# A change to a kernel

A Trainium2 kernel in raw Bass. Each change is traced through the code before it is run; then its result is given, and at the end why.

## The inputs

From the reference program:

~~~python
kernel_name = 'mk_early_fusion_d1_tok_img512_r4_073b1d'
~~~

The reference program's inputs, by name, type and shape:

~~~text
x: float32 [16, 3, 176, 208]
txt: float32 [16, 128, 128]
L0_tok_W: float32 [128, 768]
L0_tok_b: float32 [128]
L0_tok_cls_token: float32 [1, 1, 128]
L0_tok_pos_emb: float32 [1, 144, 1]
L0_attn_in_w: float32 [512, 128]
L0_attn_in_b: float32 [512]
L0_attn_conv_w: float32 [256, 1, 4]
L0_attn_conv_b: float32 [256]
L0_attn_xp_w: float32 [288, 256]
L0_attn_xp_b: float32 [288]
L0_attn_dt_w: float32 [256, 256]
L0_attn_dt_b: float32 [256]
L0_attn_A_log: float32 [256, 16]
L0_attn_D_skip: float32 [256]
L0_attn_out_w: float32 [128, 256]
L0_attn_out_b: float32 [128]
L0_attn_ln_g: float32 [128]
L0_attn_ln_b: float32 [128]
L0_ffn_Wr: float32 [128, 8]
L0_ffn_W1: float32 [8, 128, 512]
L0_ffn_b1: float32 [8, 512]
L0_ffn_W2: float32 [8, 512, 128]
L0_ffn_b2: float32 [8, 128]
~~~

## The kernel

This version passes the check below. Parts that the changes do not touch are left out, as marked.

~~~python
from contextlib import ExitStack
import concourse.bass as bass
from concourse import mybir
ALU = mybir.AluOpType
ACT = mybir.ActivationFunctionType
AX = mybir.AxisListType
F32 = mybir.dt.float32
BF16 = mybir.dt.bfloat16
I32 = mybir.dt.int32
P = 128
B = 16
NPATCH = 143
# ... lines 13 to 52 left out
def pipelined(eng, *steps):
    lag = max(g for _, g in steps)
    start = lag + 2 + lag % 2
    def turn(i):
        for body, g in steps:
            if 0 <= i - g < B:
                body(i - g, (i - g) % 2)
    for i in range(start):
        turn(i)
    with eng.Fori(start // 2, B // 2) as k:
        for p in range(2):
            for body, g in steps:
                body(k * 2 + (p - g), (p - g) % 2)
    for i in range(B, B + lag):
        turn(i)
def unrolled(eng, *steps):
    for i in range(B + max(g for _, g in steps)):
        for body, g in steps:
            if 0 <= i - g < B:
                body(i - g, (i - g) % 2)
def freed(eng, sem, b, back, per=1):
    if not isinstance(b, int):
        eng.wait_ge(sem, b * per + (1 - back) * per)
    elif b >= back:
        eng.wait_ge(sem, min(b + 1 - back, B) * per)
def nothing(*_):
    pass
def build_program(nc, patches, txt, tokw, tok_rows, tok_cols, vecs, inw, convw, xpw, xprow, xpb, dtw, alog, outw, wr,
# ... lines 81 to 88 left out
    with ExitStack() as ctx:
# ... lines 90 to 93 left out
        psum = ctx.enter_context(nc.psum_tensor("psum", [P, 8 * 512], F32))
        bank = [psum[:, i * 512:(i + 1) * 512] for i in range(8)]
# ... lines 96 to 98 left out
        xn = sb("xn", [P, B, T])
        xs = sb("xs", [P, B, NH, T])
        dt = sb("dt", [P, B, NH, T])
        dtx = sb("dtx", [P, B, NH, T])
        vec = sb("vec", [P, NV])
        nvec = sb("nvec", [P, 2 * NH])
        ident = sb("ident", [P, P])
        tri = sb("tri", [P, P])
        meanm = sb("meanm", [P, P])
        xpb_s = sb("xpb_s", [32, 1])
        xhalf = sb("xhalf", [32, 1])
        xph = sb("xph", [32, 1])
        series_at = sb("series_at", [P, 1])
        out_mean = sb("out_mean", [P, NH])
        outb_c = sb("outb_c", [P, 1])
        lane = sb("lane", [P, 2], BF16)
        inw_s = sb("inw_s", [P, 2 * NH * P])
        xpw_s = sb("xpw_s", [P, NH, 32])
        xprow_s = sb("xprow_s", [P, NH, NH * P])
        wdt = sb("wdt", [P, NH, NH * P])
        dt_bias = sb("dt_bias", [P, NH])
        dtw_s = sb("dtw_s", [P, NH, NH * P])
        outw_s = sb("outw_s", [P, NH, P])
        convw_s = sb("convw_s", [P, NH * KC])
        negA = sb("negA", [P, NH, NS])
        wr_s = sb("wr_s", [P, E])
        group = sb("group", [P, P])
        below = sb("below", [P, P])
        steps = sb("steps", [P, NSTEP, WAYS - 1], I32)
        lowx = sb("lowx", [P, P], BF16)
        def view(arr, off, *shape, rows=P, dtype=F32):
            size = 1
            for d in shape:
                size *= d
            v = arr[0:rows, off:off + (size if dtype != BF16 else size // 2)]
            if dtype != F32:
                v = v.bitcast(dtype)
            names = "abcd"[:len(shape)]
            return v if len(shape) == 1 else v.rearrange(
                f"p ({' '.join(names)}) -> p {' '.join(names)}", **dict(zip(names, shape)))
        hT = view(work, 0, B, T)
        oT = dt[:, :, :, :].rearrange("p b h t -> p (b h t)")[:, 0:B * T].rearrange("p (b t) -> p b t", b=B)
        class Scratch:
            def __init__(self, off=B * T):
                self.off = off
            def take(self, *shape, **kw):
                size = 1
                for d in shape:
                    size *= d
                v = view(work, self.off, *shape, **kw)
                self.off += size if kw.get("dtype") != BF16 else size // 2
                assert self.off <= WORK, self.off
                return v
            def two(self, *shape, **kw):
                return [self.take(*shape, **kw) for _ in range(2)]
        def row(arr, b):
            return arr[:, bass.ds(b, 1), :].rearrange("p o t -> p (o t)")
        def both(arr, b):
            return arr[:, bass.ds(b, 1), :, :].rearrange("p o h t -> p (o h) t")
        stage_done = [sem(f"stage{k}_done") for k in range(3)]
        def fence(eng, k):
            eng.drain().then_inc(stage_done[k], 1)
            eng.wait_ge(stage_done[k], 4)
        passed = sem("passed")
        def apart(eng):
            eng.sem_inc(passed, 1)
        block = ctx.enter_context(nc.Block())
        class Norm:
            def __init__(self, name, src, dst, src_ok, m, centred=None):
                self.src, self.dst, self.src_ok, self.turn = src, dst, src_ok, (self, 1)
                self.mean, self.cent, self.sq, self.var, self.log, self.rstd, self.out = (
                    sem(f"{name}_{n}") for n in ("mean", "cent", "sq", "var", "log", "rstd", "out"))
                self.cent = centred or self.cent
                self.sqb, self.logb, self.rsb = m.two(T), m.two(T), m.two(T)
            def pe_mean(self, b, s):
                pe = nc.tensor
                pe.wait_ge(self.src_ok, b + 1)
                freed(pe, self.cent, b, 1)
                pe.matmul(bank[5][:, 0:T], meanm[:, :], row(self.src, b), start=True, stop=True).then_inc(self.mean, 1)
            def pe_var(self, b, s):
# ... lines 179 to 184 stand in the diff
                act.wait_ge(self.cent, b + 1)
                freed(act, self.var, b, 2)
                act.activation(self.sqb[s], row(self.dst, b), ACT.Square).then_inc(self.sq, 1)
            def act_log(self, b, s):
                act = nc.scalar
                act.wait_ge(self.var, b + 1)
                freed(act, self.rstd, b, 2)
                act.activation(self.logb[s], bank[6][:, 0:T], ACT.Ln, bias=vec[:, V_EPS:V_EPS + 1]).then_inc(
                    self.log, 1)
            def act_exp(self, b, s):
                act = nc.scalar
                act.wait_ge(self.log, b + 1)
                freed(act, self.out, b, 2)
                act.activation(self.rsb[s], self.logb[s], ACT.Exp, scale=-0.5).then_inc(self.rstd, 1)
            def dve_center(self, b, s):
                dve = nc.vector
# ... lines 201 to 206 stand in the diff
                dve.tensor_tensor(row(self.dst, b), row(self.dst, b), self.rsb[s], ALU.mult).then_inc(self.out, 1)
        (consts_in, late_in, tok_mm, tok_ev, in_mm, in_ev, conv_tap, conv_ok, c_exp, c_log, c_sig, x_ok, pads_ok,
         nvec_ok, negA_exp, negA_ok, h_saved) = (
            sem(n) for n in ("consts_in", "late_in", "tok_mm", "tok_ev", "in_mm", "in_ev", "conv_tap", "conv_ok",
                             "c_exp", "c_log", "c_sig", "x_ok", "pads_ok", "nvec_ok", "negA_exp", "negA_ok",
                             "h_saved"))
        batch_in = [sem(f"batch_in{s}") for s in range(2)]
        m = Scratch()
        pat = [view(first, i * KT * TI, KT, TI) for i in range(2)]
        tokw_s = view(first, 2 * KT * TI, KT, P)
        dlog = [view(first, 2 * KT * TI + KT * P + i * NH * T, NH, T) for i in range(2)]
        tokr_s = m.take(P, rows=3)
        tokc_s = m.take(TI, rows=3)
        xpad = m.two(NH, T + KC - 1)
        norm_in = Norm("norm_in", hT, xn, tok_ev, m)
        EARLY = [(vec[:, :], vecs), (tokw_s, tokw), (tokr_s, tok_rows), (tokc_s, tok_cols), (meanm[:, :], mean_c),
                 (inw_s[:, :], inw), (convw_s[:, :], convw)]
        LATE = [(ident[:, :], ident_c), (xpw_s[:, :, :], xpw), (xprow_s[:, :, :], xprow), (xpb_s[:, :], xpb),
                (dtw_s[:, :, :], dtw), (negA[:, :, :], alog), (outw_s[:, :, :], outw), (wr_s[:, :], wr),
                (lane[:, :], place_c[:, 0:2]), (group[:, :], group_c), (below[:, :], below_c),
                (steps[:, :, :], steps_c), (lowx[:, :], iota_c)]
        (w_mm, w_ev, bias_ok, xp_mm, bcf_ev, dt_mm, dt_abs, dt_exp, dt_log, dt_relu, dt_ser, dt_mask, dt_sel, dt_ok,
         dtx_ok, xph_ok, tap_ok, ser_ok, fold_ok) = (sem(n) for n in (
             "w_mm", "w_ev", "bias_ok", "xp_mm", "bcf_ev", "dt_mm", "dt_abs", "dt_exp", "dt_log", "dt_relu",
             "dt_ser", "dt_mask", "dt_sel", "dt_ok", "dtx_ok", "xph_ok", "tap_ok",
             "ser_ok", "fold_ok"))
        bc_kept = [sem(f"bc_kept{s}") for s in range(2)]
        dt_kept = sem("dt_kept")
        drel = m.two(NH, T)
        dser, dmask = m.two(NH, T), m.take(NH, T, dtype=I32)
        bcf = [view(work, WORK - (2 - i) * T, T, rows=32) for i in range(2)]
        def steps_pe(pe):
            def setup():
                pe.wait_ge(late_in, 16 * len(LATE))
                for a in range(NH):
                    for k in range(NH):
                        mm = nc.tensor.matmul(bank[(4, 7)[a]][:, 0:NH * P], xprow_s[:, k, a * P:(a + 1) * P],
                                              dtw_s[:, k, :], start=(k == 0), stop=(k == NH - 1))
                    mm.then_inc(w_mm, 1)
                for h in range(NH):
                    for k in range(NH):
                        mm = nc.tensor.matmul(bank[1][:, h:h + 1], dtw_s[:, k, h * P:(h + 1) * P],
                                              vec[:, V_DTIN + k:V_DTIN + k + 1], start=(k == 0), stop=(k == NH - 1))
                mm = nc.tensor.matmul(bank[1][:, NH:NH + 1], meanm[:, :], vec[:, V_OUTB:V_OUTB + 1], start=True,
                                      stop=True)
                mm.then_inc(w_mm, 1)
                pe.wait_ge(w_ev, NH)
                pe.wait_ge(bias_ok, 2)
                pe.wait_ge(fold_ok, 1)
            def rows(b, s):
                freed(pe, bcf_ev, b, 1)
                apart(pe)
                for k in range(NH):
                    mm = nc.tensor.matmul(bank[1][0:32, 0:T], xpw_s[:, k, :], both(xs, b)[:, k, :],
                                          start=(k == 0), stop=(k == NH - 1))
                mm.then_inc(xp_mm, 1)
            def steps(b, s):
                if isinstance(b, int) and b == 0:
                    setup()
                pe.wait_ge(x_ok, b + 1)
                freed(pe, dt_relu, b, 1, NH)
                for h in range(NH):
                    for k in range(NH):
                        mm = nc.tensor.matmul(bank[(4, 7)[h]][:, 0:T], wdt[:, k, h * P:(h + 1) * P],
                                              both(xs, b)[:, k, :], start=(k == 0), stop=(k == NH - 1))
                mm.then_inc(dt_mm, 1)
            return steps, rows
        def steps_act(act):
            def setup(b, s):
                if not (isinstance(b, int) and b == 0):
                    return
                act.wait_ge(late_in, 16 * len(LATE))
                nc.scalar.activation(negA[:, :, :], negA[:, :, :], ACT.Exp).then_inc(negA_exp, 1)
                for a in range(NH):
                    act.wait_ge(w_mm, a + 1)
                    nc.scalar.copy(wdt[:, a, :], bank[(4, 7)[a]][:, 0:NH * P]).then_inc(w_ev, 1)
                act.wait_ge(bias_ok, 2)
                act.wait_ge(xph_ok, 3)
            def sp_a(b, s):
                act.wait_ge(dt_mm, b + 1)
# ... lines 287 to 295 left out
            def sp_l(b, s):
                act.wait_ge(dt_exp, b + 1)
                freed(act, dt_ok, b, 2)
                apart(act)
                nc.scalar.activation(dlog[s], both(dt, b), ACT.Ln, bias=1.0).then_inc(dt_log, 1)
            def rows(b, s):
                act.wait_ge(xp_mm, b + 1)
                if not (isinstance(b, int) and b < 2):
# ... lines 304 to 306 left out
            def sp_q(b, s):
                act.wait_ge(dt_exp, b + 1)
                freed(act, dt_sel, b, 2)
# ... lines 310 to 313 left out
        def steps_dve(dve):
            def setup(b, s):
                if not (isinstance(b, int) and b == 0):
# ... lines 317 to 338 left out
            def relu(b, s):
                dve.wait_ge(dt_abs, b + 1)
                freed(dve, dt_ok, b, 2)
# ... lines 342 to 344 left out
            def small(b, s):
                freed(dve, dt_sel, b, 1)
# ... lines 347 to 396 left out
        def start_pe(pe):
            pe.wait_ge(consts_in, 16 * len(EARLY))
            def tok(b, s):
                freed(pe, tok_ev, b, 1)
# ... lines 401 to 406 left out
            def inproj(b, s):
                pe.wait_ge(norm_in.out, b + 1)
                freed(pe, in_ev, b, 1)
                for h in range(NH):
                    mm = nc.tensor.matmul(bank[2 + h][:, 0:T],
                                          inw_s[:, h * P:(h + 1) * P], row(xn, b), start=True, stop=True)
                mm.then_inc(in_mm, 1)
            steps, rows = steps_pe(pe)
            pipelined(pe, (norm_in.pe_mean, 1), (tok, 0), (inproj, 3), (norm_in.pe_var, 1), (steps, 6), (rows, 6))
        def start_act(act):
            for dst, src in EARLY:
                act.dma_start(dst, src).then_inc(consts_in, 16)
# ... lines 419 to 421 left out
            def evict(b, s):
                act.wait_ge(tok_mm, b + 1)
                nc.scalar.copy(row(hT, b)[:, 0:TI], bank[0][:, 0:TI]).then_inc(tok_ev, 1)
            def pad(b, s):
                act.wait_ge(in_mm, b + 1)
                freed(act, conv_ok, b, 2)
# ... lines 428 to 451 left out
            pipelined(act, (c_e, 5), (tap, 4), (norm_in.act_square, 1), (c_l, 5), (evict, 0), (c_s, 5), (pad, 3),
                      (norm_in.act_log, 1), (norm_in.act_exp, 1), (setup, 6), (sp_a, 6), (rows, 6), (sp_e, 6), (sp_l, 6), (sp_q, 6))
        def start_dve(dve):
# ... lines 455 to 476 left out
            pipelined(dve, (relu, 7), (norm_in.dve_scale, 3), (small, 7), (norm_in.dve_center, 1),
                      (series, 7), (conv, 4), (total, 7), (silu, 5), (times_x, 7), (setup, 6))
        def start_pool(pool):
            for dst, src in LATE:
                pool.dma_start(dst, src).then_inc(late_in, 16)
# ... lines 482 to 510 left out
        S = {n: sem(f"scan_{n}") for n in ("clip", "src", "out", "logsum", "inp", "state", "decay", "gate", "ltail",
# ... lines 512 to 522 left out
        def until(eng, name, value):
            if not isinstance(value, int) or value > 0:
                eng.wait_ge(S[name], value)
        class Head:
# ... lines 527 to 541 left out
            def row(self, rows):
                return rows[:, self.n * B * HEAD:(self.n + 1) * B * HEAD].rearrange(
                    "p (b o t) -> p b o t", b=B, o=1).to_broadcast([P, B, NH, HEAD])
# ... lines 545 to 558 left out
        class First(Rest):
# ... lines 560 to 564 left out
            def row(self, rows):
                g, j = self.i // 2, self.i % 2
                at = g // 2 * (NS // 2 * B * HEAD) + (g % 2 * 2 + j) * 2 * REST
                return rows[:, at:at + 2 * REST].rearrange("p (b o t) -> p b o t", b=2, o=1).to_broadcast(
                    [P, 2, NH, REST])
# ... lines 570 to 581 left out
        class Pack(Rest):
            def __init__(self, k, g, clips, chunk, w):
# ... lines 584 to 586 left out
                self.last = isinstance(k, int) and k == K_LOOP - 1
# ... lines 588 to 648 left out
        def scan_pe(pe):
# ... lines 650 to 706 left out
            for x in tiles():
# ... lines 708 to 713 left out
                (add_head if x.k < K_FIRST else add_first if isinstance(x, First) else add_pack)(x)
# ... lines 715 to 721 left out
        def scan_act(act):
# ... lines 723 to 728 left out
            def gate(x):
# ... lines 730 to 732 left out
                nc.scalar.activation(x.body(psG), x.body(s_L[x.L]), ACT.Tanh, scale=0.5,
                                     bias=vec[:, V_LE:V_LE + 1]).then_inc(S["gate"], 1)
# ... lines 735 to 764 left out
            def put(x, part):
                if isinstance(x, First):
                    put_first(x, part)
                elif isinstance(x, Pack):
# ... lines 769 to 773 left out
            gate(X[0])
            log_tail(X[0])
            for k in range(K_LOOP):
# ... lines 777 to 781 left out
                if k + 1 < K_LOOP and k + 1 >= K_FIRST:
                    state_pads(X[k + 1], X[k - 3].used, 16 if isinstance(X[k + 1], Pack) else None)
                if k >= 2 and isinstance(X[k - 2], Pack):
                    put(X[k - 2], 1)
                if k + 1 < K_LOOP:
                    gate(X[k + 1])
# ... lines 788 to 791 left out
                if k and isinstance(X[k - 1], First):
# ... lines 793 to 795 left out
            def slot(s):
# ... lines 797 to 799 left out
                gate(Y[0])
                for i in range(QUAD):
                    decay(Y[i])
                    if i + 1 < QUAD:
                        state_pads(Y[i + 1], Y[i + 1].used - 16, mine)
                        gate(Y[i + 1])
# ... lines 806 to 811 left out
        def scan_dve(dve):
# ... lines 813 to 829 left out
            def clip(x, mine=None, filled=None):
                until(dve, "decay", x.k)
                if isinstance(x, Pack):
# ... lines 833 to 838 left out
                if isinstance(x, First):
# ... lines 840 to 844 left out
            def log_sum(x):
                until(dve, "clip", x.clips)
                until(dve, "gate", x.k - 1)
                if isinstance(x, Head):
                    until(dve, "ltail", x.k - 1)
                elif isinstance(x.k, int) and x.k < K_FIRST + 2:
# ... lines 851 to 853 left out
            def gated(x):
                until(dve, "gate", x.k + 1)
# ... lines 856 to 968 left out
        def scan_pool(pool):
            def source_head(x):
# ... lines 971 to 973 left out
                nc.gpsimd.tensor_tensor(
                    x.flat(s_w[x.w]).rearrange("p (b h t) -> p b h t", h=NH, t=HEAD), dtx[:, :, :, 0:HEAD],
                    x.row(s_rowB), ALU.mult).then_inc(S["src"], 1)
            def source_first(x, used):
                pool.wait_ge(first_in[x.i // 2], 32)
                until(pool, "ysum", used)
                nc.gpsimd.tensor_tensor(x.by_half(s_w[x.w])[:, :, :, 1:], x.both(dtx), x.row(s_rowB),
# ... lines 981 to 987 left out
            def out_head(x):
# ... lines 989 to 991 left out
                nc.gpsimd.tensor_tensor(w, w, x.row(s_rowC), ALU.mult).then_inc(S["out"], 1)
            def out_first(x):
                until(pool, "state", x.k + 1)
                w = x.by_half(s_w[x.w])[:, :, :, 1:]
                nc.gpsimd.tensor_tensor(w, w, x.row(s_rowC), ALU.mult).then_inc(S["out"], 1)
# ... lines 997 to 1012 left out
            def source(k):
                x = X[k]
                if isinstance(x, Head):
                    source_head(x)
                elif isinstance(x, First):
                    source_first(x, X[k - 4].used)
                else:
                    source_pack(x, X[k - 4].used, 32)
            def output(x):
                (out_head if isinstance(x, Head) else out_first if isinstance(x, First) else out_pack)(x)
            def region_read(k):
                until(pool, "clip", X[k].clips)
                until(pool, "src", k + 1)
            source(0)
            for k in range(K_LOOP):
                if k + 1 < K_FIRST:
                    source(k + 1)
                if k:
                    output(X[k - 1])
                if K_FIRST <= k + 1 < K_LOOP:
                    source(k + 1)
                if k == K_FIRST + 2:
                    pool.wait_ge(s_list, LIST_ALL)
                    pool.wait_ge(s_tabbed, 16)
                    pool.wait_ge(dt_kept, 32 * B)
                    gather_mine()
                    region_read(K_FIRST + 1)
                    gather(0)
                if k == K_FIRST + 3:
                    region_read(K_FIRST + 3)
                    gather(1)
                if k == K_FIRST + 5:
                    region_read(K_FIRST + 6)
                    gather(2)
                if k == K_FIRST + 6:
                    until(pool, "out", K_FIRST + 6)
                    gather(3)
            output(X[K_LOOP - 1])
            def slot(s):
                Y = packs(s)
                filled = s * 32 + 64
                pool.wait_ge(s_list, s * LIST_ALL + 2 * LIST_ALL)
                until(pool, "added", s * 16 + 34)
                apart(pool)
                gather_mine()
                for g in range(3):
                    gather(g)
                source_pack(Y[0], Y[0].used - 16, filled)
                for i in range(QUAD):
                    if i + 1 < QUAD:
                        source_pack(Y[i + 1], Y[i + 1].used - 16, filled)
                    if i:
                        out_pack(Y[i - 1])
                    if i == 1:
                        until(pool, "out", Y[0].k + 1)
                        apart(pool)
                        gather(3)
                out_pack(Y[QUAD - 1])
            more_slots(pool, slot)
        (z_mm, z_exp, z_log, z_sig, z_gate, yz_ok, o_mm, o_ok, h2_ok, wr_wide, h_back) = (
            sem(n) for n in ("z_mm", "z_exp", "z_log", "z_sig", "z_gate", "yz_ok", "o_mm", "o_ok", "h2_ok",
                             "wr_wide", "h_back"))
        m = Scratch()
        zsig = m.two(NH, T)
        wr_w = m.take(P + B)
        logit = bank[7][:, 0:T]
        norm1, norm2 = Norm("norm_blk", oT, oT, o_ok, m, o_ok), Norm("norm_moe", hT, xn, h2_ok, m)
        norm1.turn, norm2.turn = (norm2, 2), (norm1, -1)
        def block_pe(pe):
            def z(b, s):
                freed(pe, z_gate, b, 2)
                for h in range(NH):
                    mm = nc.tensor.matmul(bank[2 * s + h][:, 0:T], inw_s[:, (NH + h) * P:(NH + h + 1) * P],
                                          row(xn, b), start=True, stop=True)
                mm.then_inc(z_mm, 1)
            def outproj(b, s):
                pe.wait_ge(yz_ok, b + 1)
                if b == 0:
                    pe.wait_ge(fold_ok, 3 + NH)
                freed(pe, o_ok, b, 1)
                for k in range(NH):
                    mm = nc.tensor.matmul(bank[4][:, 0:T], outw_s[:, k, :], both(dtx, b)[:, k, :],
                                          start=(k == 0), stop=(k == NH - 1))
                mm.then_inc(o_mm, 1)
            def logits(b, s):
                pe.wait_ge(norm2.out, b + 1)
                if b == 0:
# ... lines 1100 to 1106 stand in the diff
                act.wait_ge(z_mm, b + 1)
                freed(act, z_gate, b, 2)
                for h in range(NH):
                    a = nc.scalar.activation(zsig[s][:, h, :], bank[2 * s + h][:, 0:T], ACT.Exp, scale=-1.0,
                                             bias=nvec[:, NH + h:NH + h + 1])
                a.then_inc(z_exp, 1)
            def z_l(b, s):
                act.wait_ge(z_exp, b + 1)
                nc.scalar.activation(zsig[s], zsig[s], ACT.Ln, bias=1.0).then_inc(z_log, 1)
# ... lines 1116 to 1123 stand in the diff
                dve.wait_ge(C["made"], i)
            made(1, nc.vector.tensor_copy(lane_no, lane[:, 0:1]))
            made(2, nc.vector.tensor_scalar(lane_next, lane_no, 1.0, None, ALU.add))
            made(3, nc.vector.tensor_scalar(next_row, lowx[:, :], lane_next, None, ALU.is_equal))
            made(4, nc.vector.tensor_tensor(to_diff, ident[:, :], next_row, ALU.subtract))
            made(5, nc.vector.memset(diff[:, T:T + 1], float(T)))
            for j in range(TPU):
                made(6 + j, nc.vector.tensor_scalar(iota[:, j * P:(j + 1) * P], lowx[:, :], float(j * P), None, ALU.add))
            made(6 + TPU, nc.vector.tensor_scalar(unit_no, lowx[:, 0:UNITS], -float(UNIT), None, ALU.mult))
            made(7 + TPU, nc.vector.tensor_scalar(slot_no, lowx[:, 0:TILES], float(P), None, ALU.mult))
            made(8 + TPU, nc.vector.tensor_scalar(slot_no, slot_no, lane_no, None, ALU.add))
            nc.vector.memset(wr_w, 0.0).then_inc(wr_wide, 1)
            dve.wait_ge(wr_wide, 1)
            nc.vector.tensor_copy(wr_w[:, B:B + P].rearrange("p (e b) -> p e b", b=B)[:, :, 0], wr_s[:, :]).then_inc(
                wr_wide, 1)
            def gate(b, s):
                dve.wait_ge(z_sig, b + 1)
                for h in range(NH):
                    a = nc.vector.scalar_tensor_tensor(both(dtx, b)[:, h, :], bank[2 * s + h][:, 0:T],
                                                       vec[:, V_INB + NH + h:V_INB + NH + h + 1], zsig[s][:, h, :],
                                                       ALU.add, ALU.mult)
                a.then_inc(z_gate, 1)
            def scale_o(b, s):
                dve.wait_ge(norm1.rstd, b + 1)
                nc.vector.scalar_tensor_tensor(row(oT, b), row(oT, b), vec[:, V_LNG:V_LNG + 1], norm1.rsb[s], ALU.mult,
                                               ALU.mult).then_inc(norm1.out, 1)
            def add(b, s):
                if isinstance(b, int) and b == 0:
                    dve.wait_ge(h_back, 16)
                dve.wait_ge(norm1.out, b + 1)
                nc.vector.scalar_tensor_tensor(row(hT, b), row(oT, b), vec[:, V_LNB:V_LNB + 1], row(hT, b), ALU.add,
                                               ALU.add).then_inc(h2_ok, 1)
            def residual(b, s):
# ... lines 1157 to 1169 stand in the diff
        rt_thr, rt_pe, rt_dve, rt_act, probs_mm, probs_cp, probs_in, b2_in, w_in = (
            sem(n) for n in ("rt_thr", "rt_pe", "rt_dve", "rt_act", "probs_mm", "probs_cp", "probs_in",
                             "b2_in", "w_in"))
        C = {n: sem(f"slot_{n}") for n in ("made", "base", "first", "diff", "step", "mm", "count", "idx")}
        lgr = view(bigx, 0, T)
        prob, flag, pick, ones_t = (view(bigx, T * i, T) for i in (1, 2, 3, 4))
        ranks = view(bigx, T * 5, T)
        sm = view(bigx, T * 6, 32)
        smi = sm.bitcast(I32)
        rowe = view(bigx, T * 6 + 32, E, rows=1)
        rowx = view(bigx, T * 6 + 32 + E, P, rows=1)
        C_MAX, C_NEG, C_SUM, C_INV, C_ROOM, C_GT, C_EQ = range(7)
        C_CAND, C_COUNTS, C_THR = 8, 12, 19
        m = Scratch()
        tin = {"x": m.take(UNIT), "h": m.take(UNIT)}
        gath = [m.take(TPU, ROW) for _ in range(3)]
        trow = {"x": gath[1].rearrange("p j c -> p (j c)")[:, 0:UNIT].rearrange("p (j c) -> p j c", c=P),
                "h": gath[2].rearrange("p j c -> p (j c)")[:, 0:UNIT].rearrange("p (j c) -> p j c", c=P)}
        xe = m.two(UNIT)
        probs_t = m.take(KB, B, E)
        reach = m.two(UNIT)
        counted = m.take(T)
        iota = view(first, 0, UNIT)
        next_row, to_diff = (view(first, UNIT + i * P, P) for i in range(2))
        slot_no, found = (view(first, UNIT + 2 * P + i * TILES, TILES) for i in range(2))
        unit_no, unit_base = (view(first, UNIT + 2 * P + 2 * TILES + i * UNITS, UNITS) for i in range(2))
        lane_no, lane_next = (view(first, UNIT + 2 * P + 2 * TILES + 2 * UNITS + i, 1) for i in range(2))
        diff = view(first, UNIT + 2 * P + 2 * TILES + 2 * UNITS + 2, T + 1)
        idx = m.take(TILES, dtype=I32)
        hid = [view(bigx, 2600 + i * FT * UNIT, FT, UNIT) for i in range(2)]
        oute = [view(bigx, 2600 + (2 * FT + i) * UNIT, TPU, P) for i in range(2)]
        b2_s = view(xn[:, :, :].rearrange("p b t -> p (b t)"), 0, E, P)
        w1_s = view(bigd, 0, E, FT * P)
        w2_s = view(bigd, E * FT * P, E, FT * P)
        assert CAP // P == 8 and B * T % UNIT == 256
        def col(c):
            return sm[:, c:c + 1]
        def coli(c):
            return smi[:, c:c + 1]
        NGA = NG + 1
        EARLY_G = 1
        t_cp, t_mm, t_ev, t_st = ({n: sem(f"rows_{w}_{n}") for n in "xh"} for w in ("cp", "mm", "ev", "st"))
        source = {"x": xn[:, :, :].rearrange("p b t -> p (b t)"), "h": work[:, 0:B * T]}
        target = {"x": x_rows, "h": out}
        def group_cp(pool, i, n=UNIT):
            for a in "xh":
                if not (isinstance(i, int) and i == 0):
                    pool.wait_ge(t_mm[a], i)
                    apart(pool)
                nc.gpsimd.tensor_copy(tin[a][:, 0:n], source[a][:, bass.ds(i * UNIT, n)]).then_inc(t_cp[a], 1)
        def group_mm(pe, a, i, n=UNIT):
            pe.wait_ge(t_cp[a], i + 1)
            if not (isinstance(i, int) and i == 0):
                pe.wait_ge(t_ev[a], i)
            bk = bank[2 if a == "x" else 3]
            for j in range(n // P):
                t = nc.tensor.transpose(bk[:, j * P:(j + 1) * P], tin[a][:, j * P:(j + 1) * P], ident[:, :])
            t.then_inc(t_mm[a], 1)
        def group_ev(act, i, n=UNIT):
            for a in "xh":
                act.wait_ge(t_mm[a], i + 1)
                if not (isinstance(i, int) and i == 0):
                    act.wait_ge(t_st[a], 16 * i)
                bk = bank[2 if a == "x" else 3]
                nc.scalar.copy(trow[a][:, 0:n // P, :], bk[:, 0:n].rearrange("p (j c) -> p j c", c=P)).then_inc(
                    t_ev[a], 1)
        def group_store(sp, i, n=UNIT):
            for a in "xh":
                sp.wait_ge(t_ev[a], i + 1)
                sp.dma_start(target[a][bass.ds(i * UNIT, n), 0:P].rearrange("(j p) c -> p j c", p=P),
                             trow[a][:, 0:n // P, :]).then_inc(t_st[a], 16)
        def rows_pool(pool):
            with pool.Fori(0, NG) as i:
                group_cp(pool, i)
            group_cp(pool, NG, B * T - NG * UNIT)
        def rows_sync(sp):
            with sp.Fori(0, NG) as i:
                group_store(sp, i)
            group_store(sp, NG, B * T - NG * UNIT)
        R_BITS = 8
# ... lines 1250 to 1629 left out
~~~

## The check

Each version is built for the chip and then run in the instruction-level simulator with its race detector on. The run must end, and the outputs must be finite and agree with the reference within bounds. A version can fail by a data race, a semaphore race, a deadlock, NaN or inf, wrong values, a read of memory that it has not written, or a refusal by the build. The simulator fills memory that was never written with NaN and refuses most reads of bytes that still belong to an earlier tile.

## Change 1, to the kernel above

~~~diff
--- before.py
+++ after.py
@@ -179,6 +179,8 @@
                 pe = nc.tensor
                 pe.wait_ge(self.sq, b + 1)
                 freed(pe, self.turn[0].log, b, self.turn[1])
+                if isinstance(b, int) and b == B - 1:
+                    freed(pe, self.log, b, 1)
                 pe.matmul(bank[6][:, 0:T], meanm[:, :], self.sqb[s], start=True, stop=True).then_inc(self.var, 1)
             def act_square(self, b, s):
                 act = nc.scalar
@@ -201,6 +203,11 @@
                 dve.wait_ge(self.mean, b + 1)
                 dve.tensor_tensor(row(self.dst, b), row(self.src, b), bank[5][:, 0:T], ALU.subtract).then_inc(
                     self.cent, 1)
+            def dve_square(self, b, s):
+                dve = nc.vector
+                dve.wait_ge(self.cent, b + 1)
+                freed(dve, self.var, b, 2)
+                dve.tensor_tensor(self.sqb[s], row(self.dst, b), row(self.dst, b), ALU.mult).then_inc(self.sq, 1)
             def dve_scale(self, b, s):
                 dve = nc.vector
                 dve.wait_ge(self.rstd, b + 1)
@@ -1100,7 +1107,7 @@
                     pe.wait_ge(wr_wide, 2)
                 nc.tensor.matmul(logit, wr_w[:, B - b:B - b + P], row(xn, b), start=(b == 0),
                                  stop=(b == B - 1))
-            unrolled(pe, (outproj, 4), (norm1.pe_var, 5), (norm2.pe_mean, 6), (z, 1), (logits, 8), (norm2.pe_var, 6))
+            unrolled(pe, (outproj, 3), (norm2.pe_mean, 5), (norm1.pe_var, 4), (logits, 8), (z, 0), (norm2.pe_var, 5))
         def block_act(act):
             nc.scalar.preload_act_table_set("natural_log_exp_and_others")
             def z_e(b, s):
@@ -1116,8 +1123,8 @@
             def z_s(b, s):
                 act.wait_ge(z_log, b + 1)
                 nc.scalar.activation(zsig[s], zsig[s], ACT.Exp, scale=-1.0).then_inc(z_sig, 1)
-            pipelined(act, (norm1.act_log, 5), (z_s, 2), (norm1.act_exp, 5), (norm2.act_square, 6),
-                      (norm1.act_square, 4), (z_e, 1), (norm2.act_log, 6), (z_l, 1), (norm2.act_exp, 6))
+            pipelined(act, (norm1.act_log, 4), (norm1.act_exp, 4), (z_s, 1), (norm1.act_square, 3), (norm2.act_log, 5),
+                      (z_e, 0), (norm2.act_exp, 5), (z_l, 0))
         def block_dve(dve):
             def made(i, ins):
                 ins.then_inc(C["made"], 1)
@@ -1157,13 +1164,14 @@
                 dve.wait_ge(o_mm, b + 1)
                 nc.vector.scalar_tensor_tensor(row(oT, b), bank[4][:, 0:T], outb_c[:, :],
                                                row(xn, b), ALU.add, ALU.add).then_inc(o_ok, 1)
-            pipelined(dve, (scale_o, 6), (add, 6), (norm2.dve_scale, 8), (gate, 3), (norm2.dve_center, 6), (residual, 4))
+            pipelined(dve, (scale_o, 5), (add, 5), (gate, 2), (norm2.dve_scale, 7), (norm2.dve_center, 5),
+                      (norm2.dve_square, 5), (residual, 3))
         def block_pool(pool):
             def gate_y(b, s):
                 pool.wait_ge(z_gate, b + 1)
                 apart(pool)
                 nc.gpsimd.tensor_tensor(both(dtx, b), both(dtx, b), both(xs, b), ALU.mult).then_inc(yz_ok, 1)
-            pipelined(pool, (gate_y, 4))
+            pipelined(pool, (gate_y, 1))
         bigx = xs[:, :, :, :].rearrange("p b h t -> p (b h t)")
         bigd = dt[:, :, :, :].rearrange("p b h t -> p (b h t)")
         bigy = dtx[:, :, :, :].rearrange("p b h t -> p (b h t)")
~~~

### Trace

1. The diff, hunk by hunk.
 - `pe_var` gains, for integer `b == B - 1`, `freed(pe, self.log, b, 1)`; bank 6, semaphore `log`, all three Norm users.
 - New `dve_square`: waits `cent`, frees on `var`, writes `self.sqb[s]`, reads `dst`, increments `sq`.
 - PE list: outproj 3, norm2.pe_mean 5, norm1.pe_var 4, logits 8, z 0, norm2.pe_var 5 (banks 4, 5, 6, 7, 0-3).
 - ACT list: norm1.log 4, norm1.exp 4, z_s 1, norm1.square 3, norm2.log 5, z_e 0, norm2.exp 5, z_l 0; norm2.act_square goes.
 - DVE list: scale_o 5, add 5, gate 2, norm2.scale 7, center 5, square 5, residual 3.
 - Pool: gate_y lag 1 instead of 4.

2. The extra wait in `pe_var`. `freed` with an integer b waits for `min(b + 1 - back, B)`, so b=15, back=1 gives `log >= 15`. For norm_in, `pipelined` on PE has lag 6, start 8; pe_var (lag 1) runs b=7..14 in the loop and b=15 as an integer at turn 16. Its turn is `(self, 1)`, so it already waits for 15 there. For norm1, 15 means log(14), which norm2.pe_var(13) already demanded through `(norm1, -1)` (15). No new cycle comes from these two.

3. Does bank 6 stay exclusive? PE turn i issues norm1.var(i-4), then norm2.var(i-5). The order is n1(0), n1(1), n2(0), n1(2), n2(1), ..., n1(15), n2(14), n2(15).
 - n1(b), b>=2: the previous user is n2(b-2); the wait is `norm2.log >= b-1`, which covers log(b-2).
 - n2(b), b<=14: the previous user is n1(b+1); the wait is `norm1.log >= min(b+2,16)`. For b=14 this is 16. It holds.
 - n2(15): the previous user is n2(14). `norm1.log >= 16` does not cover it, and with the square moved off ACT the old path through `sq` is gone. The new line gives `norm2.log >= 15`, which is log(14).
 - n1(1): `freed(..., 1, 2)` waits for nothing, and the previous user is n1(0). This one depends on ACT order and is taken next.

4. Can norm1.pe_var(1) overwrite bank 6 while log(0) reads it? It waits `norm1.sq >= 2`, from act_square(1). ACT turn 4 lists norm1.log(0), norm1.exp(0), z_s(3), norm1.square(1). act_exp(0) does `act.wait_ge(self.log, 1)` before square(1) is issued, so sq reaching 2 implies log(0) has finished. The Trainium skill's PSUM page calls a TensorE write against a ScalarE read of one bank and quadrant an error; here the wait separates them.

5. `dve_square` operands. Both inputs are `row(xn, b)` in SBUF, all 128 partitions, and the output is SBUF fp32; legal on DVE, same start quadrant. The producer is center(b) directly before it on DVE. The Trainium skill (VectorE page) says that same-engine order does not make read-after-write safe; `dve.wait_ge(self.cent, b + 1)` supplies the semaphore. norm2 has no `centred`, so `cent` is its own.
 Reuse of `sqb[s]`: b=2 waits `var >= 1`, thus var(0) has read slot 0; in the loop, the register form gives b - 1, e.g. b=9 waits 8; b=15 waits 14. Only DVE now increments norm2.sq. The later norm2.dve_scale writes xn(b) only after rstd(b), which follows sq(b) through var and log.

6. Deadlock on PE, taken at turn i.
 - outproj(i-3) needs yz_ok of i-3: gate(i-3) is DVE turn i-1. It also needs o_ok >= i-3, thus residual(i-4), DVE turn i-1.
 - norm2.pe_mean(i-5) needs add(i-5), DVE turn i. It follows scale_o(i-5), which needs norm1.exp(i-5), ACT turn i-1, which needs norm1.var(i-5), PE turn i-1.
 - norm1.pe_var(i-4) needs norm1.square(i-4), ACT turn i-1, which needs residual(i-4), DVE turn i-1; and norm2.log(i-6), ACT turn i-1.
 - z(i) needs gate(i-2), DVE turn i, which needs z_s(i-2), ACT turn i-1.
 - norm2.pe_var(i-5) needs square(i-5), DVE turn i, and norm1.log(i-4), first in ACT turn i, whose input is PE's earlier n1 var.
 Is DVE turn i blocked before square? Ahead of it stand gate(i-2) (ACT turn i-1), norm2.scale(i-7) (ACT turn i-2) and center(i-5), which needs the mean issued early in PE turn i. None needs PE's last step of turn i.

7. ACT at turn i: norm1.log needs PE turn i's n1.var(i-4); exp frees on scale_o(i-6), DVE turn i-1; square(i-3) needs residual(i-3), last in DVE turn i, whose o_mm is first in PE turn i. norm2.log(i-5) needs PE's n2.var(i-5), which needs norm1.log(i-4), already past. z_e(i) needs z(i), before n2.var on PE, and gate(i-2). So no cycle. At the start, z(2) needs gate(0) at DVE turn 2, z_s(0) at ACT turn 1: reachable. At the end, turn 20 carries n2.var(15) and norm2.log(15); logits(15) at PE turn 23 needs norm2.scale(15), DVE turn 22. All reached.

8. Loop bounds and slots: ACT lag 5 gives start 8, DVE lag 7 gives start 10, Pool lag 1 gives start 4; all even, so parity `(p - g) % 2` matches b. `add` at b=0 is turn 5, an integer, so `h_back` is still awaited. The code that issues h_back is left out; its wait is unchanged.

9. Remaining buffers. z banks 2s+h: z(b) waits gate(b-2), and gate(b) waits z_sig(b), after z_e(b). zsig[s]: z_e frees on gate(b-2); z_l and z_s wait on z_exp and z_log. Bank 4: outproj waits o_ok >= b. Bank 5: mean(b) waits cent >= b; only norm2 uses it in this list. xn(b): z(b) and residual(b) read before center(b), z through the later PE mean and residual through the later add(b), whose h2_ok that mean waits for. gate_y still waits z_gate.

10. Weighing: every new order has a wait. The riskiest access is norm2.pe_var(15) over bank 6 without ACT's square; `if isinstance(b, int) and b == B - 1` closes it, and n1(1) closes through exp(0)'s wait ahead of square(1). The values stay squares in fp32. The forecast is a pass.

Verdict before the run: it passes the check (chance of passing: 88 in 100).

### Result

The version passed the check. It also gave the right result on a Trainium2 chip.

## Why change 1 passed

A near version failed with a data race:

~~~text
PsumBankConflict: PSUM bank conflict (core 0): PE WRITE(psum) and the earlier Activation READ(psum) both use PSUM bank 6, partitions 0-31, and nothing orders them: the earlier instruction is Activation instruction #557 and engine PE is only synchronized with Activation instructions through #556.
Prior Instruction I-3566 : ACT Activation wait:S[norm_moe_rstd]>=13 out=[dt.float32@work_set+7760:[[15232, 128], [1, 272]]] in=[dt.float32@psum_set+3072:[[4096, 128], [1, 272]], dt.float32@vec_set+15:[[49, 128], [1, 1]], 1, 0] func=ActivationFunctionType.Ln  update:S[norm_moe_log]++1
[cut]
~~~

From that version to this one:

~~~diff
--- before.py
+++ after.py
@@ -180,4 +180,6 @@
                 pe.wait_ge(self.sq, b + 1)
                 freed(pe, self.turn[0].log, b, self.turn[1])
+                if isinstance(b, int) and b == B - 1:
+                    freed(pe, self.log, b, 1)
                 pe.matmul(bank[6][:, 0:T], meanm[:, :], self.sqb[s], start=True, stop=True).then_inc(self.var, 1)
             def act_square(self, b, s):
~~~

The tightest spot is bank 6, shared by `norm1.pe_var` and `norm2.pe_var`. PE turn i issues norm1 b = i-4, then norm2 b = i-5. While both run, each write follows the other norm's write, so the cross waits set by `norm1.turn, norm2.turn = (norm2, 2), (norm1, -1)` cover the previous reader. At turn 20 norm1 is finished. `norm2.pe_var(15)` then follows `norm2.pe_var(14)`, and its cross wait, `norm1.log >= 16`, says nothing about norm2's own Ln of b=14.

Before the change, `norm2.act_square(15)` stood after that Ln on ACT, so the `sq` wait carried the order. `dve_square` takes the square to DVE and removes that path. `freed(pe, self.log, b, 1)` at b=15 restores it as `norm_moe_log >= 15`.

The near version lacks only those two lines. Its message names the Ln that waits `norm_moe_rstd` >= 13, which is b=14, reading bank 6; the PE write is likely `norm2.pe_var(15)`. "Only through #556" likely means `norm1.act_exp(15)`, reached through DVE's `scale_o`, `add`, center and square; the Ln is #557, just after it.

Rule: the PSUM skill page and the message agree that two engines on one bank and quadrant need ordering.

The trace in hindsight. The forecast was right, for the real cause. Step 3 decided it: it isolated n2(15) after n2(14), saw that `norm1.log >= 16` does not cover it and that the ACT path through `sq` was gone, and closed it with `norm2.log >= 15`. The near version's message confirms this pair.

The recounts agree: starts 8, 10 and 4; the norm2 wait for b=14 is 16; square b=9 waits 8.

Step 8 leaves the issue of `h_back` to left-out lines. The pass in the simulator settles the deadlock doubts of steps 6 and 7 there, and the right result on the chip is reported separately.

To carry over. When a step moves to another engine, list the orderings its old engine's queue supplied, and check the last trip, where an alternating partner on the same PSUM bank has already ended and its cross wait no longer covers the previous reader.
